# A change to a kernel

A Trainium2 kernel in Tile. Each change is traced through the code before it is run; then its result is given, and at the end why.

## The inputs

From the reference program:

~~~python
kernel_name = 'mk_recurrent_d2_jaxref_r8_1112e0'
~~~

The reference program's inputs, by name, type and shape:

~~~text
L0_attn_x: float32 [16, 256, 128]
L0_attn_W_qkv: float32 [384, 128]
L0_attn_W_out: float32 [128, 128]
L0_attn_b_out: float32 [128]
L0_ffn_gate_w: float32 [128, 8]
L0_ffn_w1: float32 [8, 128, 64]
L0_ffn_b1: float32 [8, 64]
L0_ffn_w2: float32 [8, 64, 128]
L0_ffn_b2: float32 [8, 128]
L1_attn_theta_K: float32 [128, 128]
L1_attn_theta_V: float32 [128, 128]
L1_attn_theta_Q: float32 [128, 128]
L1_attn_W0: float32 [128, 128]
L1_attn_b0: float32 [128]
L1_ffn_Wg: float32 [128, 8]
L1_ffn_W1: float32 [8, 128, 512]
L1_ffn_b1: float32 [8, 512]
L1_ffn_W2: float32 [8, 512, 128]
L1_ffn_b2: float32 [8, 128]
~~~

## The kernel

This version passes the check below. Lines that stand in the diff are not repeated here, as marked.

~~~python
from contextlib import ExitStack
import numpy as np
import concourse.bass as bass
import concourse.tile as tile
from concourse import mybir
from concourse.bass import ds, ts
from concourse.masks import make_identity
from concourse._compat import with_exitstack
from concourse.ap import dram_disjoint_views
from concourse.bass import IndirectOffsetOnAxis
F32 = mybir.dt.float32
I32 = mybir.dt.int32
AF = mybir.ActivationFunctionType
ALU = mybir.AluOpType
AX = mybir.AxisListType
PSUM = bass.MemoryType.PSUM
P = 128
E = 8
G = 8
# ... lines 20 to 31 stand in the diff
ETA = float(np.float32(0.01) * np.float32(2.0 / 128))
def _constants():
    s = np.arange(P)[:, None]
    t = np.arange(P)[None, :]
    out = [t // BLK < s // BLK, s <= t]
    sel = np.zeros((P, 4 * P), bool)
    for e in range(E):
        sel[e, e * 64:(e + 1) * 64] = True
# ... lines 40 to 47 stand in the diff
def tile_kernel(
    ctx: ExitStack,
    tc: tile.TileContext,
    x, wqkvT, woutT, bout, gate0, w1_0, b1_0, w2_0, b2_0,
    thKT, thVT, thQT, W0T, b0, gate1, w1_1, b1_1, w2_1, b2_1, consts, out,
):
    nc = tc.nc
    wp = ctx.enter_context(tc.tile_pool(name="weights", bufs=1))
    keep = ctx.enter_context(tc.tile_pool(name="keep", bufs=1))
    p2 = ctx.enter_context(tc.tile_pool(name="p2", bufs=2))
    p3 = ctx.enter_context(tc.tile_pool(name="p3", bufs=3))
    ps_h = ctx.enter_context(tc.tile_pool(name="ps_h", bufs=3, space=PSUM))
    ps_y = ctx.enter_context(tc.tile_pool(name="ps_y", bufs=2, space=PSUM))
    ps_t = ctx.enter_context(tc.tile_pool(name="ps_t", bufs=3, space=PSUM))
    hbm = ctx.enter_context(tc.tile_pool(name="hbm", bufs=1, space=bass.MemoryType.DRAM))
    xs = x.rearrange("(g i p) d -> g p i d", p=P, i=4)
    outs = out.rearrange("(g i p) d -> g p i d", p=P, i=4)
    X = []
    for g in range(G):
        xt = keep.tile([P, 4, P], F32, tag=f"x{g}", name=f"x{g}")
        nc.sync.dma_start(out=xt, in_=xs[g])
        X.append(xt)
    def load(eng, shape, src, name):
        t = wp.tile(shape, F32, tag=name, name=name)
        eng.dma_start(out=t, in_=src)
        return t
    ident = wp.tile([P, P], F32, tag="ident", name="ident")
    make_identity(nc, ident)
    eps_t = wp.tile([P, 1], F32, tag="eps_t", name="eps_t")
    nc.gpsimd.memset(eps_t, LN_EPS)
    ones = wp.tile([P, 1], F32, tag="ones", name="ones")
    nc.gpsimd.memset(ones, 1.0)
    wqkv_sb = load(nc.scalar, [P, 3 * P], wqkvT, "wqkv_sb")
    wout_sb = load(nc.scalar, [P, P], woutT, "wout_sb")
    gate0_sb = load(nc.scalar, [P, E], gate0, "gate0_sb")
    bout_bc = load(nc.scalar, [P, P], bout.partition_broadcast(P), "bout_bc")
    consts_sb = load(nc.scalar, [P, consts.shape[1]], consts, "consts_sb")
    w1_0sb = load(nc.gpsimd, [P, E, 64], w1_0.rearrange("e d h -> d e h"), "w1_0sb")
    w2_0sb = load(nc.gpsimd, [P, 4, P], w2_0.rearrange("(q two) h d -> (two h) q d", two=2), "w2_0sb")
    b1_0sb = load(nc.gpsimd, [P, 4], b1_0, "b1_0sb")
    b2_0sb = load(nc.gpsimd, [E, P], b2_0, "b2_0sb")
    thK_sb = load(nc.gpsimd, [P, P], thKT, "thK_sb")
    thQ_sb = load(nc.gpsimd, [P, P], thQT, "thQ_sb")
    thV_sb = load(nc.gpsimd, [P, P], thVT, "thV_sb")
    W0_sb = load(nc.gpsimd, [P, P], W0T, "W0_sb")
    b0_bc = load(nc.gpsimd, [P, P], b0.partition_broadcast(P), "b0_bc")
    gate1_sb = load(nc.gpsimd, [P, E], gate1, "gate1_sb")
    wts = hbm.tile([E * P, WROW], F32, name="wts")
    rows = hbm.tile([NROW, ROW], F32, name="rows")
    res = hbm.tile([NRES, P], F32, name="res")
    wv = wts.rearrange("(e p) w -> e p w", p=P)
    for e in range(E):
        nc.sync.dma_start(out=wv[e, :, 0:4 * P], in_=w1_1[e])
        nc.sync.dma_start(
            out=wv[e, :, 4 * P:8 * P].rearrange("f (c d) -> f c d", c=4),
            in_=w2_1[e].rearrange("(c f) d -> f c d", f=P),
# ... lines 104 to 132 stand in the diff
    nc.vector.tensor_tensor(strict, upto, ident, ALU.subtract)
    WRO = wp.tile([P, 2 * P + E], F32, tag="WRO", name="WRO")
    for j, th in enumerate((thK_sb, thQ_sb)):
        thp = ps_t.tile([P, P], F32, tag="t", name=f"thp{j}")
        nc.tensor.transpose(thp, th, ident)
        thT = p2.tile([P, P], F32, tag="kvs", name=f"thT{j}")
        nc.scalar.copy(thT, thp)
        wrp = ps_t.tile([P, P], F32, tag="t", name=f"wrp{j}")
        nc.tensor.matmul(wrp, lhsT=thT, rhs=W0_sb, start=True, stop=True)
        if j == 0:
            nc.vector.tensor_tensor(WRO[:, 0:P], wrp, thV_sb, ALU.subtract)
        else:
            nc.vector.tensor_copy(WRO[:, P:2 * P], wrp)
    nc.vector.tensor_copy(WRO[:, 2 * P:], gate1_sb)
    mKK = wp.tile([P, P], F32, tag="mKK", name="mKK")
    nc.vector.tensor_scalar(mKK, earlier, -ETA, None, ALU.mult)
    mKQ = wp.tile([P, 4, P], F32, tag="mKQ", name="mKQ")
    nc.gpsimd.memset(mKQ, -ETA)
    for j in (1, 3):
        nc.vector.tensor_scalar(mKQ[:, j, :], upto, -ETA, None, ALU.mult)
    DT = [keep.tile([P, 4, P], F32, tag=f"DT{j}", name=f"DT{j}") for j in range(3)]
    for j in range(3):
        nc.gpsimd.memset(DT[j], 0.0)
    blk_in = hbm.tile([P, NT, BLK], F32, name="blk_in")
    blk_out = hbm.tile([NT * NB, BLK, BLK], F32, name="blk_out")
    def rep(ap, n):
        return ap.unsqueeze(1).to_broadcast([ap.shape[0], n, ap.shape[1]])
    def norm(layer, g, gate_sb, logits):
        xt = X[g]
        mv = p3.tile([P, 4, 2], F32, tag="mv", name=f"mv{layer}_{g}")
        for i in range(4):
            st = p3.tile([P, 6], F32, tag="st", name=f"st{layer}_{g}_{i}")
            nc.vector.bn_stats(st, xt[:, i, :])
            nc.vector.bn_aggr(mv[:, i, :], st)
        rstd = p3.tile([P, 4], F32, tag="rstd", name=f"rstd{layer}_{g}")
        nc.scalar.activation(rstd, mv[:, :, 1], AF.Sqrt, bias=eps_t)
        nc.vector.reciprocal(rstd, rstd)
# ... lines 170 to 176 stand in the diff
            )
# ... lines 178 to 183 stand in the diff
            lp = ps_t.tile([P, 4, E], F32, tag="t", name=f"lp{layer}_{g}")
            for i in range(4):
                nc.tensor.matmul(lp[:, i, :], lhsT=xnT[:, i, :], rhs=gate_sb, start=True, stop=True)
            nc.vector.tensor_copy(logits[:, ds(4 * g, 4), :], lp)
            return xnT
        R = keep.tile([P, 4, P], F32, tag=f"R{g}", name=f"R{g}")
        O = keep.tile([P, 4, P], F32, tag=f"s{g}", name=f"O{g}")
# ... lines 191 to 197 stand in the diff
    def gating(layer, logits, w):
        sh = [P, NT, E]
        red = p2.tile([P, NT], F32, tag="red", name=f"mx{layer}")
        nc.vector.tensor_reduce(red, logits, AX.X, ALU.max)
        ga = p2.tile(sh, F32, tag="ga", name=f"ga{layer}", bufs=1)
        nc.vector.tensor_tensor(ga, logits, red.unsqueeze(2).to_broadcast(sh), ALU.subtract)
        nc.scalar.activation(ga, ga, AF.Exp)
        sm = p2.tile([P, NT], F32, tag="red", name=f"sm{layer}")
        nc.vector.tensor_reduce(sm, ga, AX.X, ALU.add)
        nc.vector.reciprocal(sm, sm)
        nc.vector.tensor_tensor(ga, ga, sm.unsqueeze(2).to_broadcast(sh), ALU.mult)
        rank = p2.tile(sh, F32, tag="rank", name=f"rank{layer}", bufs=1)
        H = NT // 4
        for q in range(4):
            gq = ga[:, ts(q, H), :]
            gj = gq.unsqueeze(2).to_broadcast([P, H, E, E])
            ge = gq.unsqueeze(3).to_broadcast([P, H, E, E])
            gt = p2.tile([P, H, E, E], F32, tag="U", name=f"gt{layer}_{q}")
            eq = p2.tile([P, H, E, E], F32, tag="T", name=f"eq{layer}_{q}")
            nc.vector.tensor_tensor(gt, gj, ge, ALU.is_gt)
            nc.vector.tensor_tensor(eq, gj, ge, ALU.is_equal)
            eqf = eq.rearrange("p h e j -> p h (e j)")
            nc.vector.tensor_tensor(eqf, eqf, rep(before, H), ALU.mult)
            nc.vector.tensor_tensor(gt, gt, eq, ALU.add)
            nc.vector.tensor_reduce(rank[:, ts(q, H), :], gt, AX.X, ALU.add)
        nc.vector.tensor_scalar(rank, rank, 1.5, None, ALU.is_lt)
        nc.vector.tensor_tensor(ga, ga, rank, ALU.mult)
# ... lines 225 to 324 stand in the diff
            nc.tensor.transpose(wps[:, i, :], w[:, 4 * g + i, :], ident)
        wT = p2.tile([E, 4, P], F32, tag="wT", name=f"wT{layer}_{g}")
        nc.scalar.copy(wT, wps)
        return wT
    def attention(g, xnT):
        qp = ps_h.tile([P, 4, P], F32, tag="h", name=f"qp{g}")
        nc.tensor.matmul(qp, lhsT=wqkv_sb[:, 0:P], rhs=xnT, start=True, stop=True)
        qT = p2.tile([P, 4, P], F32, tag="U", name=f"qT{g}")
        nc.vector.tensor_scalar(qT, qp, 0.0, ATT_EPS, ALU.max, ALU.add)
        k = p2.tile([P, 4, P], F32, tag="T", name=f"k{g}")
        v = p2.tile([P, 4, P], F32, tag="TT", name=f"v{g}")
        for b in range(2):
            kvp = ps_h.tile([P, 2, 2, P], F32, tag="h", name=f"kvp{g}_{b}")
            for c in range(2):
                nc.tensor.matmul(
                    kvp[:, c], lhsT=xnT[:, 2 * b + c, :], rhs=wqkv_sb[:, P:3 * P], start=True, stop=True
                )
            nc.vector.tensor_scalar(k[:, ts(b, 2), :], kvp[:, :, 0, :], 0.0, ATT_EPS, ALU.max, ALU.add)
            nc.scalar.copy(v[:, ts(b, 2), :], kvp[:, :, 1, :])
        s = keep.tile([P, 4, P], F32, tag=f"s{g}", name=f"s0_{g}")
        for b in range(2):
            kv = ps_t.tile([P, P], F32, tag="t", name=f"kv{g}_{b}")
            for c in range(2):
                j = 2 * b + c
                nc.tensor.matmul(kv, lhsT=v[:, j, :], rhs=k[:, j, :], start=(c == 0), stop=(c == 1))
            kvs = p2.tile([P, P], F32, tag="kvs", name=f"kvs{g}_{b}")
            nc.scalar.copy(kvs, kv)
            kw = ps_t.tile([P, P + 1], F32, tag="t", name=f"kw{g}_{b}")
            nc.tensor.matmul(kw[:, 0:P], lhsT=kvs, rhs=wout_sb, start=True, stop=True)
            for c in range(2):
                nc.tensor.matmul(
                    kw[:, P:P + 1], lhsT=k[:, 2 * b + c, :], rhs=ones, start=(c == 0), stop=(c == 1)
                )
            kws = p2.tile([P, P + 1], F32, tag="kws", name=f"kws{g}_{b}")
            nc.scalar.copy(kws, kw)
            sp = ps_y.tile([P, 2, P + 1], F32, tag="y", name=f"sp{g}_{b}")
            for c in range(2):
                nc.tensor.matmul(sp[:, c, :], lhsT=qT[:, 2 * b + c, :], rhs=kws, start=True, stop=True)
            z = p3.tile([P, 2], F32, tag="z", name=f"z{g}_{b}")
            nc.vector.tensor_scalar(z, sp[:, :, P], ATT_EPS, None, ALU.add)
            nc.vector.reciprocal(z, z)
            for c in range(2):
                nc.vector.scalar_tensor_tensor(
                    s[:, 2 * b + c, :], sp[:, c, 0:P], z[:, c:c + 1], bout_bc, ALU.mult, ALU.add
                )
        return s
    def mixture0(g, xnT, w):
        wT = transposed_weights(0, g, w)
        hT2 = [p2.tile([P, 2, 4, P], F32, tag="hT", name=f"hT0_{g}_{h}") for h in range(2)]
        for q in range(4):
            hp = ps_h.tile([P, 4, P], F32, tag="h", name=f"hp0_{g}_{q}")
            nc.tensor.matmul(
                hp, lhsT=w1_0sb[:, ts(q, 2), :].rearrange("p e h -> p (e h)"), rhs=xnT, start=True, stop=True
            )
            h = hT2[q // 2][:, q % 2]
            nc.scalar.activation(h, hp, AF.Gelu, bias=b1_0sb[:, q:q + 1])
            wb = ps_h.tile([P, 4, P], F32, tag="h", name=f"wb{g}_{q}")
            nc.tensor.matmul(wb, lhsT=sel_sb[:, ts(q, P)], rhs=wT, start=True, stop=True)
            nc.vector.tensor_tensor(h, h, wb, ALU.mult)
        yp = ps_y.tile([P, 4, P], F32, tag="y", name=f"yp0_{g}")
        for i in range(4):
            for q in range(4):
                nc.tensor.matmul(yp[:, i, :], lhsT=hT2[q // 2][:, q % 2, i, :], rhs=w2_0sb[:, q, :], start=(q == 0), stop=False)
            nc.tensor.matmul(yp[:, i, :], lhsT=wT[:, i, :], rhs=b2_0sb, start=False, stop=True)
        f = p2.tile([P, 4, P], F32, tag="fk0", name=f"f0_{g}")
        nc.vector.tensor_copy(f, yp)
        return f
    def keys(g, xnT):
        n = f"_{g}"
        pp = ps_t.tile([P, 4, P], F32, tag="t", name="projk" + n)
        nc.tensor.matmul(pp, lhsT=thK_sb, rhs=xnT, start=True, stop=True)
        K = keep.tile([P, 4, P], F32, tag=f"K{g}", name="K" + n)
        nc.scalar.copy(K, pp)
        kk = ps_t.tile([P, 4, P], F32, tag="t", name="kk" + n)
        for i in range(4):
            nc.tensor.matmul(kk[:, i, :], lhsT=K[:, i, :], rhs=K[:, i, :], start=True, stop=True)
        cb = p2.tile([P, 4, BLK], F32, tag="cb", name="cb" + n)
        for i in range(NB):
            q = ts(i, BLK)
# ... lines 404 to 444 stand in the diff
            nc.tensor.matmul(a[:, 0, :], lhsT=K[:, 2 * b, :], rhs=K[:, 2 * b + 1, :], start=True, stop=True)
            nc.tensor.matmul(a[:, 1:3, :], lhsT=K[:, 2 * b, :], rhs=Q[:, ts(b, 2), :], start=True, stop=True)
            nc.tensor.matmul(a[:, 3, :], lhsT=K[:, 2 * b + 1, :], rhs=Q[:, 2 * b + 1, :], start=True, stop=True)
# ... lines 448 to 458 stand in the diff
                p = ps_t.tile([P, 2, P], F32, tag="t", name=name + n)
                for b in range(2):
                    nc.tensor.matmul(p[:, b, :], lhsT=lhs(b), rhs=rhs(b), start=True, stop=True)
                return p
            if c == 0:
                r = R[:, 0:4:2, :]
            else:
# ... lines 466 to 480 stand in the diff
            nc.tensor.matmul(op[:, 2 * b, :], lhsT=S[b][:, 1, :], rhs=EE[0][:, b, :], start=True, stop=True)
# ... lines 482 to 502 stand in the diff
            for c in range(2):
                nc.tensor.matmul(hp[:, c], lhsT=wt[:, ts(2 * c2 + c, P)], rhs=xgT, start=True, stop=True)
# ... lines 505 to 510 stand in the diff
                nc.tensor.matmul(
                    yp[:, h, :], lhsT=hT[:, c, ts(h, P)], rhs=wt[:, ds(4 * P + c * P, P)],
                    start=(c == 0), stop=(c == 3),
                )
# ... lines 515 to 525 stand in the diff
        both = []
        for k in range(2):
            t = p2.tile([P, 4, P], F32, tag=("fk0", "xn")[k], name=f"fk{k}_{g}")
            nc.sync.dma_start(
                out=t, in_=res[ds(k * NT * P + 4 * P * g, 4 * P), :].rearrange("(i p) d -> p i d", p=P)
            )
            both.append(t)
        nc.vector.tensor_tensor(both[0], both[0], both[1], ALU.add)
        return both[0]
    def gated_add(g, s, f):
        t = p2.tile([P, 4, P], F32, tag="U", name="th")
        nc.scalar.activation(t, f, AF.Tanh, scale=0.5)
        nc.vector.scalar_tensor_tensor(f, t, 1.0, f, ALU.add, ALU.mult)
        nc.vector.scalar_tensor_tensor(f, f, 0.5, s, ALU.mult, ALU.mult)
        nc.vector.tensor_tensor(X[g], X[g], f, ALU.add)
    logits0 = keep.tile([P, NT, E], F32, tag="logits", name="logits0")
    w0 = keep.tile([P, NT, E], F32, tag="w0", name="w0")
    xnT0, s0 = [], []
    for g in range(G):
# ... lines 545 to 572 stand in the diff
    from concourse.bass_utils import run_bass_kernel_spmd as run
    a = {name: np.asarray(v) for name, v in inputs.items()}
    laid = {
        "x": a["L0_attn_x"].reshape(NT * P, P),
        "wqkvT": a["L0_attn_W_qkv"].T,
        "woutT": a["L0_attn_W_out"].T,
        "bout": a["L0_attn_b_out"],
        "gate0": a["L0_ffn_gate_w"],
        "w1_0": a["L0_ffn_w1"],
        "b1_0": a["L0_ffn_b1"].reshape(4, P).T,
        "w2_0": a["L0_ffn_w2"],
        "b2_0": a["L0_ffn_b2"],
        "thKT": a["L1_attn_theta_K"].T,
        "thVT": a["L1_attn_theta_V"].T,
        "thQT": a["L1_attn_theta_Q"].T,
        "W0T": a["L1_attn_W0"].T,
        "b0": a["L1_attn_b0"],
        "gate1": a["L1_ffn_Wg"],
        "w1_1": a["L1_ffn_W1"],
        "b1_1": a["L1_ffn_b1"].reshape(E * 4, P).T,
        "w2_1": a["L1_ffn_W2"],
        "b2_1": a["L1_ffn_b2"],
        "consts": _constants(),
    }
    nc = bacc.Bacc("TRN2", target_bir_lowering=False, num_devices=1)
    arrays, args = {}, []
    for name, v in laid.items():
        v = np.ascontiguousarray(v)
        arrays[f"in_{name}_dram"] = v
        args.append(nc.dram_tensor(f"in_{name}_dram", v.shape, mybir.dt.from_np(v.dtype), kind="ExternalInput").ap())
    args.append(nc.dram_tensor("out_0_dram", (NT * P, P), F32, kind="ExternalOutput").ap())
    with tile.TileContext(nc) as tc:
        tile_kernel(tc, *args)
    r = run(nc, [arrays], core_ids=[0])
    return r.results[0]["out_0_dram"].reshape(16, 256, P)
~~~

## The check

Each version is built for the chip and then run in the instruction-level simulator with its race detector on. The run must end, and the outputs must be finite and agree with the reference within bounds. A version can fail by a data race, a semaphore race, a deadlock, NaN or inf, wrong values, a read of memory that it has not written, or a refusal by the build. The simulator fills memory that was never written with NaN and refuses most reads of bytes that still belong to an earlier tile. Tile gives a tile its slot at its first write; tiles of one tag take their slots in the order in which the code first writes them, while other ready work may be reordered; a deadlock over slots is found when the kernel is built.

## Change 1, to the kernel above

~~~diff
--- before.py
+++ after.py
@@ -20,12 +20,18 @@
 NT = 32
 BLK = 32
 NB = P // BLK
+STEPS = 15
 SLOT = 256
 NS = (2 * NT * P + E * (SLOT - 1)) // SLOT
+CAP = NT * P // SLOT
 ROW = P + 2
-NROW = NS * SLOT
-NRES = 2 * NT * P + NROW
+PADS = 6
+NFILL = 43
+NROW = NFILL * PADS * P
+assert NROW == (E * CAP + 1) * SLOT
+NRES = 2 * NT * P + PADS * P
 WROW = 2 * 4 * P + 4 + P
+BATCH = 8
 LN_EPS = 1e-5
 ATT_EPS = 1e-6
 TOP_EPS = 1e-9
@@ -40,8 +46,8 @@
     out.append(sel)
     before = np.arange(E)[None, :] < np.arange(E)[:, None]
     out.append(np.broadcast_to(before.reshape(1, E * E), (P, E * E)))
-    e, i = np.divmod(np.arange(E * NT), NT)
-    for row in (E - e, i > 0, np.arange(NS)):
+    e, i = np.divmod(np.arange(E * BATCH), BATCH)
+    for row in (E - e, i > 0, np.arange(NS), np.arange(E) * CAP * SLOT):
         out.append(np.broadcast_to(row[None, :], (P, row.size)))
     return np.concatenate(out, axis=1).astype(np.float32)
 @with_exitstack
@@ -104,29 +110,26 @@
         )
         nc.sync.dma_start(out=wv[e, :, 8 * P:8 * P + 4], in_=b1_1[:, ts(e, 4)])
         nc.sync.dma_start(out=wv[e, :, 8 * P + 4:], in_=b2_1[e].partition_broadcast(P))
-    half = NROW // P // 13
-    rows_q = rows.rearrange("(q p j) w -> q p j w", q=13, p=P)
-    for q in range(13):
-        pad = p2.tile([P, half, ROW], F32, tag="hT", name=f"pad{q}")
-        nc.gpsimd.memset(pad, 0.0)
-        nc.gpsimd.iota(
-            pad[:, :, ROW - 1].bitcast(I32), pattern=[[1, half]],
-            base=2 * NT * P + q * P * half, channel_multiplier=half,
-        )
+    pad = p2.tile([P, PADS, ROW], F32, tag="hT", name="pad")
+    nc.gpsimd.memset(pad, 0.0)
+    nc.gpsimd.iota(
+        pad[:, :, ROW - 1].bitcast(I32), pattern=[[1, PADS]], base=2 * NT * P, channel_multiplier=PADS,
+    )
+    rows_q = rows.rearrange("(q p j) w -> q p j w", q=NFILL, p=P)
+    for q in range(NFILL):
         nc.sync.dma_start(out=rows_q[q], in_=pad)
     nc.sync.dma_start(out=res[ds(NRES - P, P), :], in_=pad[:, 0, 0:P])
-    xw = keep.tile([P, NT, ROW], F32, tag="xw", name="xw")
-    nc.gpsimd.iota(xw[:, :, ROW - 1].bitcast(I32), pattern=[[P, NT]], base=0, channel_multiplier=1)
-    to2 = keep.tile([P, NT, 1], I32, tag="to2", name="to2")
-    nc.gpsimd.iota(to2, pattern=[[P, NT]], base=NT * P, channel_multiplier=1)
+    to = keep.tile([P, NT, 2], I32, tag="to", name="to")
+    nc.gpsimd.iota(to, pattern=[[P, NT], [NT * P, 2]], base=0, channel_multiplier=1)
     earlier = consts_sb[:, 0:P]
     upto = consts_sb[:, P:2 * P]
     sel_sb = consts_sb[0:E, ds(2 * P, 4 * P)]
     before = consts_sb[:, ds(6 * P, E * E)]
     after_b = 6 * P + E * E
-    falling = consts_sb[:, ds(after_b, E * NT)].rearrange("p (e i) -> p e i", e=E)
-    not_first = consts_sb[:, ds(after_b + E * NT, E * NT)]
-    slot_no = consts_sb[0:1, ds(after_b + 2 * E * NT, NS)]
+    falling = consts_sb[:, ds(after_b, E * BATCH)].rearrange("p (e i) -> p e i", e=E)
+    not_first = consts_sb[:, ds(after_b + E * BATCH, E * BATCH)]
+    slot_no = consts_sb[0:1, ds(after_b + 2 * E * BATCH, NS)]
+    region = consts_sb[:, ds(after_b + 2 * E * BATCH + NS, E)]
     ones_sq = wp.tile([P, P], F32, tag="ones_sq", name="ones_sq")
     nc.gpsimd.memset(ones_sq, 1.0)
     strict = wp.tile([P, P], F32, tag="strict", name="strict")
@@ -170,7 +173,8 @@
         if layer == 0:
             xn = p2.tile([P, 4, P], F32, tag="xn", name=f"xn{layer}_{g}")
         else:
-            xn = xw[:, ts(g, 4), 0:P]
+            XW[g] = p3.tile([P, 2, 4, ROW], F32, tag="xw", name=f"xw{g}", bufs=3)
+            xn = XW[g][:, 0, :, 0:P]
         for i in range(4):
             nc.vector.tensor_scalar(
                 xn[:, i, :], xt[:, i, :], mv[:, i, 0:1], rstd[:, i:i + 1], ALU.subtract, ALU.mult
@@ -178,6 +182,10 @@
         tp = ps_t.tile([P, 4, P], F32, tag="t", name=f"tp{layer}_{g}")
         for i in range(4):
             nc.tensor.transpose(tp[:, i, :], xn[:, i, :], ident)
+        if layer == 1:
+            nc.gpsimd.tensor_copy(XW[g][:, 1, :, 0:P], xn)
+            for k in range(2):
+                nc.gpsimd.tensor_copy(XW[g][:, k, :, ROW - 1].bitcast(I32), to[:, ts(g, 4), k])
         xnT = keep.tile([P, 4, P], F32, tag=f"xnT{g}", name=f"xnT{layer}_{g}")
         nc.scalar.copy(xnT, tp)
         if layer == 0:
@@ -191,7 +199,7 @@
         for i in range(4):
             rp = ps_h.tile([P, 2 * P + E], F32, tag="h", name=f"rp{g}_{i}")
             nc.tensor.matmul(rp, lhsT=xnT[:, i, :], rhs=WRO, start=True, stop=True)
-            nc.vector.tensor_copy(logits[:, :, 4 * g + i], rp[:, 2 * P:])
+            nc.vector.tensor_copy(logits[:, :, 4 * (g % 2) + i], rp[:, 2 * P:])
             nc.vector.tensor_tensor(R[:, i, :], rp[:, 0:P], b0_bc, ALU.add)
             nc.vector.tensor_tensor(O[:, i, :], rp[:, P:2 * P], b0_bc, ALU.add)
         return xnT, R, O
@@ -225,100 +233,100 @@
         tw = p2.tile([P, NT], F32, tag="red", name=f"tw{layer}")
         nc.vector.tensor_reduce(tw, ga, AX.X, ALU.add)
         nc.vector.tensor_tensor(w, rank, tw.unsqueeze(2).to_broadcast(sh), ALU.mult)
-    def dispatch(L):
-        sh = [P, E, NT]
-        def flat(name):
-            return keep.tile([P, NT], F32, tag=name, name=name)
-        room = [p2.tile([P, 4, E * NT], F32, tag="hT", name=f"d_room{j}") for j in range(2)]
-        names = []
-        def full(name):
-            names.append(name)
-            j = len(names) - 1
-            return room[j // 4][:, j % 4].rearrange("p (e i) -> p e i", e=E)
+    parts_r = dram_disjoint_views(rows, 2 * NT)
+    free = keep.tile([P, E], F32, tag="free", name="free")
+    nc.vector.tensor_copy(free, region)
+    def dispatch(q, L):
+        n = BATCH
+        sh, sh2 = [P, E, n], [P, 2, E, n]
+        def tl(name, shape):
+            return p2.tile(shape, F32, tag=name, name=f"{name}_{q}")
         def over(ap):
             return ap.unsqueeze(1).to_broadcast(sh)
         def reduce(out, in_, op):
             nc.vector.tensor_reduce(out, in_.rearrange("p e i -> p i e"), AX.X, op)
         V = nc.vector
-        m1, m2, r, Z = flat("d_m1"), flat("d_m2"), flat("d_r"), flat("d_z")
-        D, V1, O1, O2, S = full("d_d"), full("d_v"), full("d_o1"), full("d_o2"), full("d_s")
-        reduce(m1, L, ALU.max)
-        V.tensor_tensor(D, L, over(m1), ALU.subtract)
-        ex = full("d_ex")
+        D, V1, S, ex = (tl(x, sh) for x in ("d_d", "d_v", "d_s", "d_ex"))
+        O, OV = tl("d_o", sh2), tl("d_ov", sh2)
+        m, r = tl("d_m", [P, n]), tl("d_r", [P, n])
+        reduce(m, L, ALU.max)
+        V.tensor_tensor(D, L, over(m), ALU.subtract)
         nc.scalar.activation(ex, D, AF.Exp)
         V.scalar_tensor_tensor(V1, D, 0.0, falling, ALU.is_equal, ALU.mult)
         reduce(r, V1, ALU.max)
-        V.tensor_tensor(O1, V1, over(r), ALU.is_equal)
-        V.scalar_tensor_tensor(D, O1, -3.0e38, D, ALU.mult, ALU.min)
-        reduce(m2, D, ALU.max)
-        V.tensor_tensor(V1, D, over(m2), ALU.is_equal)
+        V.tensor_tensor(O[:, 0], V1, over(r), ALU.is_equal)
+        V.scalar_tensor_tensor(D, O[:, 0], -3.0e38, D, ALU.mult, ALU.min)
+        reduce(m, D, ALU.max)
+        V.tensor_tensor(V1, D, over(m), ALU.is_equal)
         V.tensor_tensor(V1, V1, falling, ALU.mult)
-        r2 = flat("d_r2")
-        reduce(r2, V1, ALU.max)
-        V.tensor_tensor(O2, V1, over(r2), ALU.is_equal)
-        V.tensor_tensor(S, O1, O2, ALU.add)
-        cp = ps_t.tile([P, 2, E * NT], F32, tag="t", name="cp")
-        Sf = S.rearrange("p e i -> p (e i)")
-        nc.tensor.matmul(cp[:, 0], lhsT=strict, rhs=Sf, start=True, stop=True)
-        nc.tensor.matmul(cp[:, 1], lhsT=ones_sq, rhs=Sf, start=True, stop=True)
-        tot = full("d_tot")
-        V.tensor_copy(tot, cp[:, 1].rearrange("p (e i) -> p e i", e=E))
-        run = full("d_run")
+        reduce(r, V1, ALU.max)
+        V.tensor_tensor(O[:, 1], V1, over(r), ALU.is_equal)
+        V.tensor_tensor(S, O[:, 0], O[:, 1], ALU.add)
+        SC = tl("d_sc", sh)
         V.tensor_tensor_scan(
-            run.rearrange("p e i -> p (e i)"), not_first, tot.rearrange("p e i -> p (e i)"),
+            SC.rearrange("p e i -> p (e i)"), not_first, S.rearrange("p e i -> p (e i)"),
             0.0, ALU.mult, ALU.add,
         )
-        nb = keep.tile([P, E], F32, tag="d_nb", name="d_nb")
-        V.tensor_scalar(nb, run[:, :, NT - 1], 1.0 / SLOT, (SLOT - 1) / (2.0 * SLOT), ALU.mult, ALU.add)
+        V.tensor_tensor(V1, SC, S, ALU.subtract)
+        cp = ps_t.tile([P, E * n + E], F32, tag="t", name=f"cp{q}")
+        nc.tensor.matmul(cp[:, 0:E * n], lhsT=strict, rhs=S.rearrange("p e i -> p (e i)"), start=True, stop=False)
+        nc.tensor.matmul(cp[:, 0:E * n], lhsT=ones_sq, rhs=V1.rearrange("p e i -> p (e i)"), start=False, stop=True)
+        last = tl("d_last", [P, E])
+        V.tensor_copy(last, SC[:, :, n - 1])
+        nc.tensor.matmul(cp[:, E * n:], lhsT=ones_sq, rhs=last, start=True, stop=True)
+        V.tensor_tensor(
+            S, cp[:, 0:E * n].rearrange("p (e i) -> p e i", e=E), free.unsqueeze(2).to_broadcast(sh), ALU.add
+        )
+        V.tensor_tensor(free, free, cp[:, E * n:], ALU.add)
+        V.tensor_tensor(OV, O, S.unsqueeze(1).to_broadcast(sh2), ALU.mult)
+        at = tl("d_at", [P, 2, n])
+        V.tensor_reduce(at, OV.rearrange("p k e i -> p k i e"), AX.X, ALU.add)
+        place = p2.tile([P, 2, n], I32, tag="d_place", name=f"place{q}")
+        V.tensor_copy(place, at)
+        reduce(r, ex, ALU.add)
+        V.tensor_tensor(OV, O, ex.unsqueeze(1).to_broadcast(sh2), ALU.mult)
+        V.tensor_reduce(at, OV.rearrange("p k e i -> p k i e"), AX.X, ALU.add)
+        V.scalar_tensor_tensor(r, r, TOP_EPS, at[:, 0, :], ALU.mult, ALU.add)
+        V.tensor_tensor(r, r, at[:, 1, :], ALU.add)
+        V.reciprocal(r, r)
+        for h in range(BATCH // 4):
+            V.tensor_tensor(
+                XW[2 * q + h][:, :, :, P], at[:, :, ts(h, 4)],
+                r[:, ts(h, 4)].unsqueeze(1).to_broadcast([P, 2, 4]), ALU.mult,
+            )
+        for i in range(BATCH):
+            for k in range(2):
+                nc.gpsimd.indirect_dma_start(
+                    out=parts_r[2 * (BATCH * q + i) + k],
+                    out_offset=IndirectOffsetOnAxis(ap=place[:, k, i:i + 1], axis=0),
+                    in_=XW[2 * q + i // 4][:, k, i % 4, :], in_offset=None,
+                )
+    def slot_table():
+        V = nc.vector
+        nb = keep.tile([1, E], F32, tag="d_nb", name="d_nb")
+        V.tensor_tensor(nb, free[0:1], region[0:1], ALU.subtract)
+        V.tensor_scalar(nb, nb, 1.0 / SLOT, (SLOT - 1) / (2.0 * SLOT), ALU.mult, ALU.add)
         V.tensor_scalar(nb, nb, 12582912.0, None, ALU.add)
         V.tensor_scalar(nb, nb, 12582912.0, None, ALU.subtract)
-        ends = keep.tile([P, E], F32, tag="d_ends", name="d_ends")
-        V.tensor_tensor_scan(ends, ones_sq[:, 0:E], nb, 0.0, ALU.mult, ALU.add)
-        V.tensor_tensor(nb, ends, nb, ALU.subtract)
-        V.tensor_scalar(nb, nb, float(SLOT), None, ALU.mult)
-        V.tensor_tensor(run, run, tot, ALU.subtract)
-        V.tensor_tensor(run, run, cp[:, 0].rearrange("p (e i) -> p e i", e=E), ALU.add)
-        V.tensor_tensor(run, run, nb.unsqueeze(2).to_broadcast(sh), ALU.add)
-        place = keep.tile([P, 2, NT], I32, tag="place", name="place")
-        for k, O in enumerate((O1, O2)):
-            V.tensor_tensor(V1, O, run, ALU.mult)
-            reduce(r, V1, ALU.add)
-            V.tensor_copy(place[:, k, :], r)
-        le = keep.tile([1, NS, E], F32, tag="d_le", name="d_le")
+        ends = keep.tile([1, E], F32, tag="d_ends", name="d_ends")
+        V.tensor_tensor_scan(ends, ones_sq[0:1, 0:E], nb, 0.0, ALU.mult, ALU.add)
+        sh = [1, NS, E]
+        le = keep.tile(sh, F32, tag="d_le", name="d_le")
         V.tensor_tensor(
-            le, ends[0:1].unsqueeze(1).to_broadcast([1, NS, E]),
-            slot_no.unsqueeze(2).to_broadcast([1, NS, E]), ALU.is_le,
+            le, ends.unsqueeze(1).to_broadcast(sh), slot_no.unsqueeze(2).to_broadcast(sh), ALU.is_le
         )
         sx = keep.tile([1, NS], F32, tag="d_sx", name="d_sx")
         V.tensor_reduce(sx, le, AX.X, ALU.add)
         expert = keep.tile([1, NS], I32, tag="expert", name="expert")
         V.tensor_scalar(expert, sx, float(E - 1), None, ALU.min)
-        reduce(Z, ex, ALU.add)
-        V.reciprocal(Z, Z)
-        V.tensor_tensor(ex, ex, over(Z), ALU.mult)
-        p1, p2_ = flat("d_p1"), flat("d_p2")
-        for O, pk in ((O1, p1), (O2, p2_)):
-            V.tensor_tensor(V1, O, ex, ALU.mult)
-            reduce(pk, V1, ALU.add)
-        V.scalar_tensor_tensor(r, p1, TOP_EPS, p2_, ALU.add, ALU.add)
-        V.reciprocal(r, r)
-        V.tensor_tensor(xw[:, :, P], p1, r, ALU.mult)
-        V.tensor_tensor(p2_, p2_, r, ALU.mult)
-        parts = dram_disjoint_views(rows, 2 * NT)
-        for i in range(NT):
-            if i % 4 == 0:
-                g4 = ts(i // 4, 4)
-                x2 = p3.tile([P, 4, ROW], F32, tag="x2", name=f"x2_{i}", bufs=2)
-                nc.scalar.copy(x2[:, :, 0:P], xw[:, g4, 0:P])
-                nc.scalar.copy(x2[:, :, P], p2_[:, g4])
-                V.tensor_copy(x2[:, :, P + 1:].bitcast(I32), to2[:, g4, :])
-            for k in range(2):
-                nc.gpsimd.indirect_dma_start(
-                    out=parts[2 * i + k],
-                    out_offset=IndirectOffsetOnAxis(ap=place[:, k, i:i + 1], axis=0),
-                    in_=(x2[:, i % 4, :] if k else xw[:, i, :]), in_offset=None,
-                )
-        return expert
+        V.tensor_tensor(le, le, nb.unsqueeze(1).to_broadcast(sh), ALU.mult)
+        st = keep.tile([1, NS], F32, tag="d_st", name="d_st")
+        V.tensor_reduce(st, le, AX.X, ALU.add)
+        V.scalar_tensor_tensor(st, sx, float(CAP), st, ALU.mult, ALU.subtract)
+        V.tensor_tensor(st, st, slot_no, ALU.add)
+        where = keep.tile([1, NS], I32, tag="where", name="where")
+        V.tensor_scalar(where, st, float(E * CAP), None, ALU.min)
+        return expert, where
     def transposed_weights(layer, g, w):
         wps = ps_t.tile([E, 4, P], F32, tag="t", name=f"wps{layer}_{g}")
         for i in range(4):
@@ -404,41 +412,45 @@
             nc.vector.tensor_scalar(cb[q], kk[q, :, q], 1.0, -ETA, ALU.add, ALU.mult)
         nc.sync.dma_start(out=blk_in[:, ts(g, 4), :], in_=cb)
         return K
-    def invert_blocks():
-        NBK = p2.tile([P, BLK, BLK], F32, tag="hT", name="NBK")
+    NH = NT // 2
+    def invert_blocks(half):
+        m = NB * NH
+        NBK = p2.tile([P, BLK, BLK], F32, tag="hT", name=f"NBK{half}")
         src = blk_in.rearrange("(i s) c t -> c i s t", i=NB)
         for i in range(NB):
-            nc.sync.dma_start(out=NBK[i * NT:(i + 1) * NT], in_=src[:, i])
-        TB = p2.tile([P, BLK, BLK], F32, tag="hT", name="TB")
-        nc.vector.memset(TB, 0.0)
-        nc.vector.memset(TB.rearrange("p c r -> p (c r)")[:, ::BLK + 1], 1.0)
+            nc.sync.dma_start(out=NBK[i * NH:(i + 1) * NH], in_=src[ts(half, NH), i])
+        TB = p2.tile([P, BLK, BLK], F32, tag="hT", name=f"TB{half}")
+        nc.vector.memset(TB[0:m], 0.0)
+        nc.vector.memset(TB[0:m].rearrange("p c r -> p (c r)")[:, ::BLK + 1], 1.0)
         for j in range(BLK - 1):
             n = BLK - 1 - j
-            sh = [P, j + 1, n]
-            tmp = p2.tile([P, (BLK // 2) ** 2], F32, tag="tmp", name=f"inv{j}")
-            t = tmp[:, 0:(j + 1) * n].rearrange("p (c r) -> p c r", r=n)
+            sh = [m, j + 1, n]
+            tmp = p2.tile([P, (BLK // 2) ** 2], F32, tag="tmp", name=f"inv{half}_{j}")
+            t = tmp[0:m, 0:(j + 1) * n].rearrange("p (c r) -> p c r", r=n)
             nc.vector.tensor_tensor(
-                t, NBK[:, j, j + 1:].unsqueeze(1).to_broadcast(sh),
-                TB[:, 0:j + 1, j].unsqueeze(2).to_broadcast(sh), ALU.mult,
+                t, NBK[0:m, j, j + 1:].unsqueeze(1).to_broadcast(sh),
+                TB[0:m, 0:j + 1, j].unsqueeze(2).to_broadcast(sh), ALU.mult,
             )
-            nc.vector.tensor_tensor(TB[:, 0:j + 1, j + 1:], TB[:, 0:j + 1, j + 1:], t, ALU.add)
-        nc.sync.dma_start(out=blk_out, in_=TB)
-    blk_by = blk_out.rearrange("(i c) s r -> i s c r", i=NB)
+            nc.vector.tensor_tensor(TB[0:m, 0:j + 1, j + 1:], TB[0:m, 0:j + 1, j + 1:], t, ALU.add)
+        nc.sync.dma_start(out=blk_out[ts(half, m)], in_=TB[0:m])
+    blk_by = blk_out.rearrange("(h i c) s r -> h i s c r", h=2, i=NB)
     def solve(g, xnT, K, R, s):
         n = f"_{g}"
         D = DT[g % 3]
         for i in range(NB):
             q = ts(i, BLK)
-            nc.sync.dma_start(out=D[q, :, q], in_=blk_by[i, :, ts(g, 4), :])
+            nc.sync.dma_start(out=D[q, :, q], in_=blk_by[g // 4, i, :, ts(g % 4, 4), :])
         qp = ps_t.tile([P, 4, P], F32, tag="t", name="projq" + n)
         nc.tensor.matmul(qp, lhsT=thQ_sb, rhs=xnT, start=True, stop=True)
         Q = p2.tile([P, 4, P], F32, tag="fk0", name="Q" + n)
         nc.scalar.copy(Q, qp)
+        yield
         kk = ps_t.tile([P, 4, P], F32, tag="t", name="kk2" + n)
         for i in range(4):
             nc.tensor.matmul(kk[:, i, :], lhsT=K[:, i, :], rhs=K[:, i, :], start=True, stop=True)
         B = p2.tile([P, 4, P], F32, tag="xn", name="B" + n)
         nc.vector.scalar_tensor_tensor(B, kk, 1.0, rep(mKK, 4), ALU.add, ALU.mult)
+        yield
         S = []
         for b in range(2):
             a = ps_t.tile([P, 4, P], F32, tag="t", name=f"sa{b}" + n)
@@ -448,11 +460,13 @@
             Sb = p2.tile([P, 4, P], F32, tag=("T", "TT")[b], name=f"S{b}" + n)
             nc.vector.scalar_tensor_tensor(Sb, a, 1.0, mKQ, ALU.add, ALU.mult)
             S.append(Sb)
+            yield
         mp = ps_t.tile([P, 4, P], F32, tag="t", name="mp" + n)
         for j in range(4):
             nc.tensor.matmul(mp[:, j, :], lhsT=B[:, j, :], rhs=D[:, j, :], start=True, stop=True)
         MT = p2.tile([P, 4, P], F32, tag="U", name="MT" + n)
         nc.scalar.copy(MT, mp)
+        yield
         EE = []
         for c in range(2):
             def two(name, lhs, rhs):
@@ -466,15 +480,18 @@
                 rp = two("r2p", lambda b: S[b][:, 0, :], lambda b: EE[0][:, b, :])
                 r = p2.tile([P, 2, P], F32, tag="R2", name="R2" + n)
                 nc.vector.tensor_tensor(r, rp, R[:, 1:4:2, :], ALU.add)
+                yield
             yp = two(f"y{c}p", lambda b: D[:, 2 * b + c, :], lambda b: r[:, b, :])
             y = p2.tile([P, 2, P], F32, tag="y", name=f"y{c}" + n)
             nc.scalar.copy(y, yp)
+            yield
             e = y
             for k in range(NB - 1):
                 p = two(f"e{c}{k}p", lambda b: MT[:, 2 * b + c, :], lambda b: e[:, b, :])
                 en = p2.tile([P, 2, P], F32, tag=f"e{c}", name=f"e{c}{k}" + n)
                 nc.vector.tensor_tensor(en, p, y, ALU.add)
                 e = en
+                yield
             EE.append(e)
         op = ps_t.tile([P, 4, P], F32, tag="t", name="op" + n)
         for b in range(2):
@@ -482,21 +499,36 @@
             nc.tensor.matmul(op[:, 2 * b + 1, :], lhsT=S[b][:, 2, :], rhs=EE[0][:, b, :], start=True, stop=False)
             nc.tensor.matmul(op[:, 2 * b + 1, :], lhsT=S[b][:, 3, :], rhs=EE[1][:, b, :], start=False, stop=True)
         nc.vector.tensor_tensor(s, op, s, ALU.add)
+        yield
     parts_y = dram_disjoint_views(res, 2 * NS)
-    def slot(s, expert):
-        e = nc.values_load(
-            expert[0:1, s:s + 1], engines=[mybir.EngineType.SP], min_val=0, max_val=E - 1,
-            skip_runtime_bounds_check_because="the number is a sum of comparisons, capped at E - 1",
+    rows_s = rows.rearrange("(b h p) w -> b h p w", h=2, p=P)
+    WT, XG, XT, HT = {}, {}, {}, {}
+    def fetch(s, table):
+        why = "the numbers are sums of comparisons and counts, capped"
+        e, at = (
+            nc.values_load(
+                t[0:1, s:s + 1], engines=[mybir.EngineType.SP], min_val=0, max_val=top,
+                skip_runtime_bounds_check_because=why,
+            )
+            for t, top in zip(table, (E - 1, E * CAP))
         )
-        wt = p3.tile([P, WROW], F32, tag="wt", name=f"wt{s}", bufs=3)
+        xg = p3.tile([P, 2, ROW], F32, tag="xg", name=f"xg{s}", bufs=4)
+        nc.sync.dma_start(out=xg, in_=rows_s[ds(at, 1)].rearrange("o h p w -> p (o h) w"))
+        wt = p3.tile([P, WROW], F32, tag="wt", name=f"wt{s}", bufs=4)
         nc.sync.dma_start(out=wt, in_=wv[ds(e, 1)].rearrange("o p w -> (o p) w"))
-        xg = p3.tile([P, 2, ROW], F32, tag="xg", name=f"xg{s}", bufs=3)
-        nc.sync.dma_start(out=xg, in_=rows[ts(s, SLOT), :].rearrange("(h p) w -> p h w", p=P))
+        XG[s], WT[s] = xg, wt
+    def turn(s):
+        xg = XG.pop(s)
+        go = p3.tile([P, 2, 2], F32, tag="go", name=f"go{s}", bufs=6)
+        nc.vector.tensor_copy(go.bitcast(I32), xg[:, :, P:].bitcast(I32))
         xp = ps_t.tile([P, 2, P], F32, tag="t", name=f"xp{s}")
         for h in range(2):
             nc.tensor.transpose(xp[:, h, :], xg[:, h, 0:P], ident)
         xgT = p2.tile([P, SLOT], F32, tag="xgT", name=f"xgT{s}")
         nc.vector.tensor_copy(xgT, xp.rearrange("p h t -> p (h t)"))
+        XT[s] = xgT, go
+    def hidden(s):
+        wt, xgT = WT[s], XT[s][0]
         hT = p2.tile([P, 4, SLOT], F32, tag="hT", name=f"hT1_{s}")
         for c2 in range(2):
             hp = ps_h.tile([P, 2, SLOT], F32, tag="h", name=f"hp1_{s}_{c2}")
@@ -505,6 +537,9 @@
             for c in range(2):
                 j = 8 * P + 2 * c2 + c
                 nc.scalar.activation(hT[:, 2 * c2 + c], hp[:, c], AF.Gelu, bias=wt[:, j:j + 1])
+        HT[s] = hT
+    def result(s):
+        wt, hT, go = WT.pop(s), HT.pop(s), XT.pop(s)[1]
         yp = ps_y.tile([P, 2, P], F32, tag="y", name=f"yp1_{s}")
         for h in range(2):
             for c in range(4):
@@ -515,11 +550,11 @@
         y = p3.tile([P, 2, P], F32, tag="y", name=f"y{s}")
         nc.vector.tensor_tensor(y, yp, rep(wt[:, 8 * P + 4:], 2), ALU.add)
         for h in range(2):
-            nc.vector.tensor_scalar(y[:, h, :], y[:, h, :], xg[:, h, P:P + 1], None, ALU.mult)
+            nc.vector.tensor_scalar(y[:, h, :], y[:, h, :], go[:, h, 0:1], None, ALU.mult)
         for h in range(2):
             nc.gpsimd.indirect_dma_start(
                 out=parts_y[2 * s + h],
-                out_offset=IndirectOffsetOnAxis(ap=xg[:, h, P + 1:P + 2].bitcast(I32), axis=0),
+                out_offset=IndirectOffsetOnAxis(ap=go[:, h, 1:2].bitcast(I32), axis=0),
                 in_=y[:, h, :], in_offset=None,
             )
     def gathered(g):
@@ -545,28 +580,55 @@
         xnT0.append(norm(0, g, gate0_sb, logits0))
         s0.append(attention(g, xnT0[g]))
     gating(0, logits0, w0)
+    XW, first, K1 = {}, [], []
     for g in range(G):
         gated_add(g, s0[g], mixture0(g, xnT0[g], w0))
-    logits1 = keep.tile([P, E, NT], F32, tag="logits1", name="logits1")
-    first = [norm(1, g, None, logits1) for g in range(G)]
-    expert = dispatch(logits1)
-    K1 = [keys(g, first[g][0]) for g in range(G)]
-    invert_blocks()
-    solved = []
-    def next_solve():
-        g = len(solved)
-        xnT, R, O = first[g]
-        solve(g, xnT, K1[g], R, O)
-        solved.append(O)
-    for g in range(4):
-        next_solve()
+        if g % 2 == 0:
+            logits1 = p2.tile([P, E, BATCH], F32, tag="logits1", name=f"logits1_{g}")
+        first.append(norm(1, g, None, logits1))
+        K1.append(keys(g, first[g][0]))
+        if g % 2:
+            dispatch(g // 2, logits1)
+        if g % 4 == 3:
+            invert_blocks(g // 4)
+    table = slot_table()
+    def both(g):
+        a, b = (solve(j, first[j][0], K1[j], first[j][1], first[j][2]) for j in (g, g + 1))
+        for _ in range(STEPS):
+            for one in (a, b):
+                next(one)
+                yield
+    def steps():
+        for g in range(0, G, 2):
+            yield from both(g)
+    work = steps()
+    def some(n):
+        for _ in range(n):
+            next(work, None)
+    for s in range(3):
+        fetch(s, table)
+    some(2 * STEPS)
+    turn(0)
+    hidden(0)
+    turn(1)
+    done = 0
     for s in range(NS):
-        slot(s, expert)
-        if s in (6, 16, 26, 34):
-            next_solve()
+        for half in range(2):
+            if half == 0:
+                if s + 3 < NS:
+                    fetch(s + 3, table)
+                if s + 1 < NS:
+                    hidden(s + 1)
+            else:
+                if s + 2 < NS:
+                    turn(s + 2)
+                result(s)
+            due = min(6 * STEPS, (2 * s + half + 1) * 6 * STEPS // (2 * NS - 6))
+            some(due - done)
+            done = due
     for g in range(G):
         f = gathered(g)
-        gated_add(g, solved[g], f)
+        gated_add(g, first[g][2], f)
         nc.sync.dma_start(out=outs[g], in_=X[g])
 def kernel(**inputs):
     import concourse.bacc as bacc
~~~

### Trace

1. Hunks in order.
- Constants: `STEPS=15`, `NS=(8192+2040)//256=39`, `CAP=16`, `NROW=43*6*128=33024=129*256`, `NRES=8960`, `BATCH=8`.
- `_constants`: rows of 64, 64, 39, 8 columns; `region=e*4096`.
- One `pad` (tag hT) fills 43 chunks of `rows`; `to` [P,32,2] replaces `xw` and `to2`.
- `norm`: `XW[g]` [P,2,4,130], tag xw, bufs 3; GpSimd copies; logits column `4*(g%2)+i`.
- `dispatch(q, L)` per pair of groups, `free`, `parts_r`, PSUM `cp`; new `slot_table`.
- `invert_blocks(half)` on 64 partitions; `blk_by` gains `h`.
- `solve` becomes a generator.
- `slot` splits into `fetch`, `turn`, `hidden`, `result`; wt and xg bufs 4, go bufs 6.
- The driver interleaves everything.

2. Fill. `rows_q` is 43×128×6, matching `NROW`. Pad indices are 8192+6p+j, at most 8959 = `NRES-1`. `to[p,i,k]=p+128i+4096k`, at most 8191. Before, each pad row had its own index in `res`; now row r carries 8192+(r mod 768).

3. Do repeated pad indices collide? `parts_y = dram_disjoint_views(res, 2 * NS)` declares the 78 scatters of `result` disjoint, so Tile puts no order between them. One scatter covers 128 consecutive rows, so its indices are unique inside one DMA. Across scatters: every unused slot reads block `where = E*CAP = 128`, rows 32768..33023. 32768 mod 768 = 512, so they target `res` rows 8704..8831 (h=0) and 8832..8959 (h=1).

Used slots number Σ ceil(n_e/256) with Σ n_e = 8192: between 32 and 39. With counts near 1024 the expected sum is about 32+4 = 36, leaving about 3 unused. For s ≥ `ends[7]`: `sx=8`, `st=128-total+s`, capped at 128. Slots 37 and 38, if both unused, write the same 128 `res` rows through `parts_y[74]` and `parts_y[76]`.

Padding in partial slots collides too: region starts are 4096e mod 768 = 0, 256, 512 repeating, so tail blocks of different experts share residues, and the padded ends of those blocks share `res` rows.

4. Does anything order these writes indirectly? The source `y` has tag "y" in p3, 3 slots. The first write of y(s+3) waits for both DMAs of y(s), so scatters three slots apart are ordered. Scatters of s, s+1 and s+2 are not. The Trainium skill, DMA: Bandwidth & Descriptors, states that a later descriptor on the same engine and queue may finish before an earlier one has written, and that only the completion semaphore orders DMAs. Two unused slots are adjacent by construction, so their writes to `res[8704:8960]` are unordered. The bytes are never read by `gathered` (rows below 8192), but it is a write against a write. In the earlier version no two scatters shared a row; the diff removes that property.

The early write `res[ds(NRES - P, P), :]` covers 8832..8959 under the name `res`; the scatters depend through `xg` on fills issued earlier on the sync queue, which does not itself prove that write complete. Whether the views inherit it is builder behaviour that the printed lines do not show.

5. `XW` bytes. Columns 0:128 for k=0 come from `tensor_scalar`, for k=1 from the GpSimd copy; column 129 from `to`; column 128 from `dispatch` before the scatters. All 130 columns are written. Slots: XW0, XW1, `dispatch(0)`, XW2 takes the third slot, XW3 waits for the scatters of `dispatch(0)`, which need nothing later. No cycle there.

6. `dispatch` arithmetic. `cp` is 72 fp32, one bank. The third matmul's `start=True` clears bits after the first group has finished; the data stays. Position = `free` + earlier partitions in the tile (`strict`) + all partitions of earlier tiles (`ones_sq` on `SC - S`). `free` is read for `S` before its update, in program order. A token picks an expert at most once, so n_e ≤ 4096 = `CAP*SLOT`, and the `parts_r` rows are truly disjoint. Weights: ex1/(ex1+ex2+eps·Z), algebraically the old p1/(p1+p2+eps). `m` and `r` are rewritten only after their last reads. Each vector instruction has at most one PSUM input.

7. `slot_table`. `nb` = round(n/256+255/512) = ceil(n/256). For e=`sx`: `st = 16e - start_e + s`, the block inside region e. An empty expert adds 1 to `sx` and 0 to the start, which is consistent. `rows_s` has 129 blocks, so `max_val=128` is in range, and every block was filled.

8. `invert_blocks`. m=64. `NBK[16i:16(i+1)]` is a DMA destination, where partition start 16 raises no quadrant concern; vector work starts at partition 0. `src[ts(half,16), i]` reads tiles written by `keys` of g=0..3 before half 0. `blk_out` order (h i c) matches `blk_by`. Tag hT, 2 slots: NBK and TB take both after `mixture0(3)` has released hT2; `mixture0(4)` waits for them, and they need nothing later. `pad` holds one slot until 44 DMAs end, delaying only.

9. Yield count in `solve`: 1+1+2+1 = 5; c=0 gives 1+3; c=1 gives 1+1+3; final 1. Total 15 = `STEPS`. Steps needed 4×30 = 120; supplied 30 + `min(90, ...)`, reaching 90 at 2s+half+1 = 72 ≤ 78. All solves finish.

10. Two solves on 2-slot tags. T and TT: a and b hold one each until `op`. U: one each. Tag y in p2: y0a, y0b, then y1a needs y0a, last read at e02a, earlier. Tag e0: e00a, e00b, then e01a. `tensor_tensor(en, p, y)` reads PSUM `p` and `y`, not `e`; e00a's last reader is the matmul producing `p`, so e01a takes its slot. e02a and e02b then hold e0; c=1 uses tag e1. `D = DT[g % 3]` differs inside a pair. The next pair's S needs the previous `op`, which is earlier in order. PSUM tiles are consumed before each yield. This closes without a cycle.

11. Slot pipeline. At s, half 0: `fetch(s+3)` makes wt s..s+3 live, 4 slots; wt(s-1) was released by `result(s-1)`. hT(s) and hT(s+1) fill 2 slots. xgT(s+2) follows `hidden(s+1)`. go has 3 live of 6. `xg` is read only in `turn`. The last trips are guarded by `< NS`, and all dictionary pops find their keys.

12. Space, bytes per partition. Added: XW 3×4160 = 12480, a fourth wt 4624, a fourth xg 1040, dispatch tags about 6 KiB; removed: `xw` 16640, x2 4160, `logits1`, flats, 1.5 KiB of constants. Growth is about 2 KiB; the full total cannot be formed from the printed lines.

13. Weighing. Values, slots and indices close, and the colliding rows are never read, so the output should be right. The open fault is step 3: unordered scatters into the same padding rows of `res`, present whenever two slots are unused, which the counts make likely. It shows only if the detector follows the actual rows of indirect writes across the disjoint views. A build refusal for space is possible but unsupported. The forecast is a data race on `res` late in the slot loop, with a pass as the next likeliest outcome.

Verdict before the run: it fails with a data race (chance of passing: 42 in 100).

### Result

The version failed with a data race.

~~~text
RaceCondition: Single-core race (core 0)
WRITE(res_135) without proper synchronization with prior op WRITE(res_135) that updates DMASW2_49 to 304, but this WRITE only waited on DMASW2_49 >= 288. Both are SDMA packets (numbered per (queue, engine) ring, over the whole run, in the order their producers registered them): prior is packet #146 on SWDGE queue 0 (qPoolDynamic) engine 0; current is packet #148 on SWDGE queue 0 (qPoolDynamic) engine 0: same ring (engine 0), but no packet from #146 up to (not including) #148 carries DMB or WB, and a bit on the later packet itself orders nothing before it. Remedy: DMB or WB on the earlier packe [cut]
Prior Instruction I-5118 :  PL DMACopy wait:S[DVE_49]>=1062 out=[dt.float32@res_135_set:[[128, 8960], [1, 128]]] in=[dt.float32@y36_5112_set:[[256, 128], [1, 128]], dt.int32@go36_4986_set+1:[[4, 128], [1, 1]], R[Pool_last_index_5116]] queue=qPoolDynamic mode=Copy oob_is_err=True cce_op=AluOpType.bypass single_packet=False ant_dge_precooked=False  update:S[DMASW2_49]+=16
Current Instruction I-5148 :  PL DMACopy wait:S[DVE_49]>=1065 out=[dt.float32@res_135_set:[[128, 8960], [1, 128]]] in=[dt.float32@y37_5142_set:[[256, 128], [1, 128]], dt.int32@go37_5043_set+1:[[4, 128], [1, 1]], R[Pool_last_index_5146]] queue=qPoolDynamic mode=Copy oob_is_err=True cce_op=AluOpType.bypass single_packet=False ant_dge_precooked=False  update:S[DMASW4_49]+=16
~~~

## Trying a fix

Steps 3 and 4 found it: I-5118 scatters y36 and I-5148 scatters y37, both for h=0, to repeated padding rows of `res_135`; the later waits for 288, not 304. The remedy line is cut. Each slot needs its own padding rows, which keeps the views of `parts_y` truly disjoint.

~~~diff
--- before.py
+++ after.py
@@ -30,5 +30,5 @@
 NROW = NFILL * PADS * P
 assert NROW == (E * CAP + 1) * SLOT
-NRES = 2 * NT * P + PADS * P
+NRES = 2 * NT * P + NS * PADS * P
 WROW = 2 * 4 * P + 4 + P
 BATCH = 8
@@ -522,4 +522,11 @@
         go = p3.tile([P, 2, 2], F32, tag="go", name=f"go{s}", bufs=6)
         nc.vector.tensor_copy(go.bitcast(I32), xg[:, :, P:].bitcast(I32))
+        at = p3.tile([P, 2, 2], F32, tag="at", name=f"at{s}", bufs=1)
+        nc.vector.tensor_copy(at[:, :, 0], go[:, :, 1].bitcast(I32))
+        nc.vector.tensor_scalar(
+            at[:, :, 1], at[:, :, 0], 2 * NT * P - 0.5, float(s * PADS * P), ALU.is_gt, ALU.mult
+        )
+        nc.vector.tensor_tensor(at[:, :, 0], at[:, :, 0], at[:, :, 1], ALU.add)
+        nc.vector.tensor_copy(go[:, :, 1].bitcast(I32), at[:, :, 0])
         xp = ps_t.tile([P, 2, P], F32, tag="t", name=f"xp{s}")
         for h in range(2):
~~~

A slot's 256 consecutive rows have distinct residues mod 768, and the shift `s * PADS * P` separates slots, so all 78 scatters are disjoint. The largest index is 8959 + 38*768 = 38143, which is `NRES - 1`, and fp32 holds it exactly; indices below 8192 stay. The risks are the integer conversions, one small added tile, a larger `res` in DRAM, and a fault that the race hid. They are modest against a pass. Chance of passing: 83 in 100.

The patched version passed the check.

The run confirms that a separate padding range per slot removes the race and that the integer conversions and space hold; the patched version was not run on a chip. The patch cures the fault and adds no order between the scatters. It gives up the compact `res`, which grows from 8960 to 38144 rows. "Each slot needs its own padding rows" is too strong: completion waits between colliding scatters would also do.

## Why change 1 failed

The deciding rule is that sharing a DMA ring does not order two writes. It comes from the message and from the Trainium skill, DMA: Bandwidth & Descriptors, which leaves a kernel author the completion semaphore. Before the change each padding row carried its own index, so the `parts_y` views were truly disjoint.

Only the checker objects: in the failing version `gathered` reads rows below 8192, never the colliding ones (chip not run).

The trace in hindsight. Steps 3 and 4 decided it. The number of unused slots was a guess; the step took slots 37 and 38 as its example, and the message names 36 and 37.

Step 12 is false: "dispatch tags about 6 KiB" is 5056 bytes. "Growth is about 2 KiB" is about zero, with 24408 bytes added and 24608 removed before padding. Its claim that the full total cannot be formed from the printed lines is false too: every line of the kernel stands in the listing or in the diff.

The result shows that the detector follows the real rows across the views and that the build accepted space and slots. The second collision, padding in partly filled slots, is absent from the patched version, since the shift differs for every slot. The early write to `res[ds(NRES - P, P), :]` remains there and drew no report.

To carry over. When a change reuses padding rows or dummy destination indices for scatters issued through `dram_disjoint_views`, compute the actual destination rows of neighbouring scatters, unused slots included. Any row shared by two scatters that neither a completion wait or an explicit GpSimd drain nor, within one ring, a barrier bit such as the message names puts in order is a write-write race, even if the row is never read.
